# Filler transposes on the TensorEngine during load, attention-start and FFN-start waits, to hold the PE clock up

A Trainium2 kernel in raw Bass, reviewed for correctness before it was run.

## The reference

~~~python
import numpy as np
import jax
import jax.numpy as jnp
def _softmax(x, axis=-1):
    return jax.nn.softmax(x, axis=axis)
def _gelu(x):
    return jax.nn.gelu(x, approximate=True)
def _silu(x):
    return jax.nn.silu(x)
def _sigmoid(x):
    return jax.nn.sigmoid(x)
def _layernorm(x, axis=-1, eps=1e-05):
    m = jnp.mean(x, axis=axis, keepdims=True)
    v = jnp.var(x, axis=axis, keepdims=True)
    return (x - m) / jnp.sqrt(v + eps)
def _scatter_add(tgt, idx, src, axis=0):
    return tgt.at[idx].add(src)
def _segment_sum(src, seg, n):
    return jax.ops.segment_sum(src, seg, n)
kernel_name = 'mk_vit_tower_d1_tok_img256_r4_21b163'
def setup_inputs(seed: int=0):
    np.random.seed(seed)
    _w = jnp.asarray
    def _rec_inputs():
        import jax
        import jax.numpy as jnp
        _rk = jax.random.key(seed)
        x = -0.000392918 + 0.999932 * jax.random.normal(jax.random.fold_in(_rk, 1), (8, 1, 128, 512), jnp.float32)
        return x
    x = _rec_inputs()
    def _L0_tok_setup():
        import jax, jax.numpy as jnp
        import numpy as np
        PATCH = 8
        EMBED = 64
        N_MELS = 128
        N_FRAMES = 512
        BATCH = 64
        NUM_PATCHES = N_MELS // PATCH * (N_FRAMES // PATCH)
        key = jax.random.key(seed)
        k1, k2, k3, k4 = jax.random.split(key, 4)
        x = jax.random.normal(k1, (BATCH, 1, N_MELS, N_FRAMES), dtype=jnp.float32)
        W = jax.random.normal(k2, (EMBED, PATCH * PATCH), dtype=jnp.float32) * (1.0 / np.sqrt(PATCH * PATCH))
        b = jax.random.normal(k3, (EMBED,), dtype=jnp.float32) * 0.01
        pos_embed = jax.random.normal(k4, (1, NUM_PATCHES, EMBED), dtype=jnp.float32) * 0.02
        return {'x': x, 'W': W, 'b': b, 'pos_embed': pos_embed}
    _L0_tok_all = _L0_tok_setup()
    _L0_tok_in = {k: v for k, v in _L0_tok_all.items() if k in ('W', 'b', 'pos_embed')}
    del _L0_tok_all
    def _L0_attn_setup():
        import jax, jax.numpy as jnp
        import numpy as np
        NUM_HEADS = 8
        def _to_heads(y, R, C, H, hd):
            y = y.reshape(R, C, H, hd).transpose(0, 2, 1, 3)
            y = jnp.transpose(y, (2, 1, 0, 3)).reshape(1, H, C, R * hd)
            return y
        def _reference_tuple_inner(x, Wq, bq, Wk, bk, Wv, bv):
            R, C, E = x.shape
            H = NUM_HEADS
            hd = E // H
            q = _to_heads(x @ Wq.T + bq, R, C, H, hd)
            k = _to_heads(x @ Wk.T + bk, R, C, H, hd)
            v = _to_heads(x @ Wv.T + bv, R, C, H, hd)
            d = q.shape[-1]
            q = jax.nn.softmax(q, axis=-1)
            k = jax.nn.softmax(k, axis=-2)
            q = q * jnp.asarray(float(d) ** 0.5, dtype=q.dtype)
            attn_weights = jnp.einsum('bhnd,bhmd->bhnm', q, k).sum(0)
            context = jnp.einsum('bhnd,bhne->bhde', k, v)
            out = jnp.einsum('bhnd,bhde->hbne', q, context)
            out = out.reshape(H, C, R, hd)
            out = jnp.transpose(out, (2, 1, 0, 3)).reshape(R, C, E)
            return (out, attn_weights)
        key = jax.random.key(seed)
        ks = jax.random.split(key, 7)
        R, C, E = (16, 512, 64)
        x = jax.random.normal(ks[0], (R, C, E), dtype=jnp.float32)
        s = 0.02
        Wq = jax.random.normal(ks[1], (E, E), dtype=jnp.float32) * s
        bq = jax.random.normal(ks[2], (E,), dtype=jnp.float32) * s
        Wk = jax.random.normal(ks[3], (E, E), dtype=jnp.float32) * s
        bk = jax.random.normal(ks[4], (E,), dtype=jnp.float32) * s
        Wv = jax.random.normal(ks[5], (E, E), dtype=jnp.float32) * s
        bv = jax.random.normal(ks[6], (E,), dtype=jnp.float32) * s
        return {'x': x, 'Wq': Wq, 'bq': bq, 'Wk': Wk, 'bk': bk, 'Wv': Wv, 'bv': bv}
    _L0_attn_all = _L0_attn_setup()
    _L0_attn_in = {k: v for k, v in _L0_attn_all.items() if k in ('Wq', 'bq', 'Wk', 'bk', 'Wv', 'bv')}
    del _L0_attn_all
    def _L0_ffn_setup():
        import jax, jax.numpy as jnp
        import numpy as np
        B, S, D, E, H, K = (4, 1024, 64, 8, 128, 2)
        key = jax.random.key(seed)
        ks = jax.random.split(key, 6)
        x = jax.random.normal(ks[0], (B, S, D), jnp.float32)
        Wg = jax.random.normal(ks[1], (D, E), jnp.float32) * 0.02
        bg = jnp.zeros((E,), jnp.float32)
        W1 = jax.random.normal(ks[2], (E, D, H), jnp.float32) * 0.02
        b1 = jnp.zeros((E, H), jnp.float32)
        W2 = jax.random.normal(ks[3], (E, H, D), jnp.float32) * 0.02
        b2 = jnp.zeros((E, D), jnp.float32)
        return {'x': x, 'Wg': Wg, 'bg': bg, 'W1': W1, 'b1': b1, 'W2': W2, 'b2': b2}
    _L0_ffn_all = _L0_ffn_setup()
    _L0_ffn_in = {k: v for k, v in _L0_ffn_all.items() if k in ('Wg', 'bg', 'W1', 'b1', 'W2', 'b2')}
    del _L0_ffn_all
    return {'x': x, 'L0_tok_W': _L0_tok_in['W'], 'L0_tok_b': _L0_tok_in['b'], 'L0_tok_pos_embed': _L0_tok_in['pos_embed'], 'L0_attn_Wq': _L0_attn_in['Wq'], 'L0_attn_bq': _L0_attn_in['bq'], 'L0_attn_Wk': _L0_attn_in['Wk'], 'L0_attn_bk': _L0_attn_in['bk'], 'L0_attn_Wv': _L0_attn_in['Wv'], 'L0_attn_bv': _L0_attn_in['bv'], 'L0_ffn_Wg': _L0_ffn_in['Wg'], 'L0_ffn_bg': _L0_ffn_in['bg'], 'L0_ffn_W1': _L0_ffn_in['W1'], 'L0_ffn_b1': _L0_ffn_in['b1'], 'L0_ffn_W2': _L0_ffn_in['W2'], 'L0_ffn_b2': _L0_ffn_in['b2']}
def reference(x, L0_tok_W, L0_tok_b, L0_tok_pos_embed, L0_attn_Wq, L0_attn_bq, L0_attn_Wk, L0_attn_bk, L0_attn_Wv, L0_attn_bv, L0_ffn_Wg, L0_ffn_bg, L0_ffn_W1, L0_ffn_b1, L0_ffn_W2, L0_ffn_b2):
    import jax
    import jax.numpy as jnp
    def _L0_tok_ref(x, W, b, pos_embed):
        import jax, jax.numpy as jnp
        import numpy as np
        PATCH = 8
        EMBED = 64
        N_MELS = 128
        N_FRAMES = 512
        BATCH = 64
        NUM_PATCHES = N_MELS // PATCH * (N_FRAMES // PATCH)
        B = x.shape[0]
        mp, fp = (N_MELS // PATCH, N_FRAMES // PATCH)
        xs = x[:, 0]
        patches = xs.reshape(B, mp, PATCH, fp, PATCH).transpose(0, 1, 3, 2, 4).reshape(B, mp * fp, PATCH * PATCH)
        emb = jnp.einsum('bnk,ek->bne', patches, W) + b
        return emb + pos_embed
    def _L0_attn_ref(x, Wq, bq, Wk, bk, Wv, bv):
        import jax, jax.numpy as jnp
        import numpy as np
        NUM_HEADS = 8
        def _to_heads(y, R, C, H, hd):
            y = y.reshape(R, C, H, hd).transpose(0, 2, 1, 3)
            y = jnp.transpose(y, (2, 1, 0, 3)).reshape(1, H, C, R * hd)
            return y
        def _reference_tuple_inner(x, Wq, bq, Wk, bk, Wv, bv):
            R, C, E = x.shape
            H = NUM_HEADS
            hd = E // H
            q = _to_heads(x @ Wq.T + bq, R, C, H, hd)
            k = _to_heads(x @ Wk.T + bk, R, C, H, hd)
            v = _to_heads(x @ Wv.T + bv, R, C, H, hd)
            d = q.shape[-1]
            q = jax.nn.softmax(q, axis=-1)
            k = jax.nn.softmax(k, axis=-2)
            q = q * jnp.asarray(float(d) ** 0.5, dtype=q.dtype)
            attn_weights = jnp.einsum('bhnd,bhmd->bhnm', q, k).sum(0)
            context = jnp.einsum('bhnd,bhne->bhde', k, v)
            out = jnp.einsum('bhnd,bhde->hbne', q, context)
            out = out.reshape(H, C, R, hd)
            out = jnp.transpose(out, (2, 1, 0, 3)).reshape(R, C, E)
            return (out, attn_weights)
        return _reference_tuple_inner(x, Wq, bq, Wk, bk, Wv, bv)[0]
    def _L0_ffn_ref(x, Wg, bg, W1, b1, W2, b2):
        import jax, jax.numpy as jnp
        import numpy as np
        B, S, D, E, H, K = (4, 1024, 64, 8, 128, 2)
        Bv, Sv, Dv = x.shape
        gate_scores = x @ Wg + bg
        _, idx = jax.lax.top_k(gate_scores, K)
        mask = jax.nn.one_hot(idx, E, dtype=x.dtype).sum(axis=-2)
        xf = x.reshape(-1, Dv)
        mf = mask.reshape(-1, E)
        h = jax.nn.gelu(jnp.einsum('td,edh->teh', xf, W1) + b1[None], approximate=False)
        y = jnp.einsum('teh,ehd->ted', h, W2) + b2[None]
        out = jnp.einsum('ted,te->td', y, mf)
        return out.reshape(Bv, Sv, Dv)
    h = _L0_tok_ref(x, L0_tok_W, L0_tok_b, L0_tok_pos_embed)
    h = h + _L0_attn_ref(_layernorm(h, axis=-1), L0_attn_Wq, L0_attn_bq, L0_attn_Wk, L0_attn_bk, L0_attn_Wv, L0_attn_bv)
    h = h + _L0_ffn_ref(_layernorm(h, axis=-1), L0_ffn_Wg, L0_ffn_bg, L0_ffn_W1, L0_ffn_b1, L0_ffn_W2, L0_ffn_b2)
    return h
_drawn_inputs = setup_inputs
def setup_inputs(seed=0):
    import zlib
    import numpy as np
    out = dict(_drawn_inputs(seed))
    spreads = {'L0_ffn_bg': (0.0, 0.1), 'L0_ffn_b1': (0.0, 0.539), 'L0_ffn_b2': (0.0, 0.1)}
    factors = {'L0_tok_b': 3.119,
     'L0_attn_Wq': 8.0,
     'L0_attn_bq': 53.809,
     'L0_attn_Wk': 8.0,
     'L0_attn_bk': 42.011}
    for name, (base, spread) in spreads.items():
        noise = np.random.default_rng([zlib.crc32(name.encode()), seed]).standard_normal(out[name].shape)
        drawn = base * np.exp(spread * noise) if base else spread * noise
        out[name] = jnp.asarray(drawn.astype(out[name].dtype))
    for name, factor in factors.items():
        out[name] = (out[name] * factor).astype(out[name].dtype)
    return out
~~~

## The kernel before

This version passed the check below.

Parts that the change does not touch are left out, as marked.

~~~python
from contextlib import ExitStack
import concourse.bass as bass
from concourse import mybir
F32 = mybir.dt.float32
F32R = mybir.dt.float32r
ALU = mybir.AluOpType
ACT = mybir.ActivationFunctionType
AX = mybir.AxisListType
P = 128
R = 8
C = 1024
E = 64
NH = 8
HD = E // NH
PATCH = 8
ROW = R * E
NX = 8
HID = 128
NG = 16
GT = 4
GW = GT * E
NM = 18
KM = E + NM
EPS = 1e-5
BIG = float(2 ** 100)
FAR = -3.0e38
# ... lines 27 to 34 left out
def kernel_body(nc, x, tok_w, tok_b, pos, wq, bq, wk, bk, wv, bv, wg, bg, w1, b1, w2, b2,
                          c_ident, c_rows, c_coef, c_prio, c_bias, out):
    h_dram = nc.dram_tensor("residual_by_patch", (C, ROW), F32, kind="Internal").ap()
    with ExitStack() as ctx:
        def sb(name, shape, dt=F32):
            return ctx.enter_context(nc.sbuf_tensor(name, shape, dt))
        def sem(name):
            return ctx.enter_context(nc.semaphore(name))
        ident = sb("ident", [P, P])
        w_rows = sb("w_rows", [E, 4, 2, E])
        w_bd = sb("w_bd", [P, 4, P])
# ... lines 46 to 121 left out
        ps = ctx.enter_context(nc.psum_tensor("ps", [P, 8, 512], F32))
# ... lines 123 to 149 left out
        STEPS = range(-2, NH + 1)
# ... lines 151 to 153 left out
        B_EMB, B_K, B_Q, B_V, B_KMAX, B_CTX, B_EQT, B_ATT = range(8)
        B_DOWN, B_T, B_GATE, B_YT = 4, 5, 6, 7
# ... lines 156 to 175 left out
        def _(sp):
            sp.dma_start(ident[:], c_ident).then_inc(ld_ident, 16)
            load_x(sp, 0)
            sp.dma_start(tokb_sb[:], tok_b.partition_broadcast(P)).then_inc(ld_bias, 16)
# ... lines 180 to 283 left out
        def _(act):
# ... lines 285 to 315 left out
            def context_scaled(g):
                act.wait_ge(kinv_ready, g + 1)
                for half in (slice(0, E), slice(E, P)):
                    nc.scalar.activation(ctx_bd[half, g % 2, half], ps[half, B_CTX, 0:E], ACT.Copy,
                                         scale=kinv[half, g % 2:g % 2 + 1]).then_inc(ctx_ready, 1)
            def queries_copy(g):
# ... lines 322 to 380 left out
            mask_copy(0, 0)
            squares(2, 0)
            group(0, 0, first=True)
            with act.Fori(0, 6) as i:
                group(2 * i + 1, 1)
                group(2 * i + 2, 0)
            group(13, 1, norm=False)
            group(14, 0, norm=False)
            group(15, 1, prep=False, norm=False)
        @block.vector
        def _(dve):
            chain = Chain(dve, dve_chain)
            for part in range(2):
                for q in range(2):
                    for fh in (1, 0):
                        regroup_x(dve, nc.vector.tensor_copy, part, fh, q)
            dve.wait_ge(zeroed, 4)
            dve.wait_ge(wt_ps, 1)
            wt = ps[:, 7, 0:4 * E].rearrange("k (w e) -> k w e", w=4)
            nc.vector.tensor_copy(w_bd[0:E, :, 0:E], wt[0:E]).then_inc(wbd_ready, 1)
            nc.vector.tensor_copy(w_bd[E:P, :, E:P], wt[E:P]).then_inc(wbd_ready, 1)
            for t in range(0, 8, 2):
                dve.wait_ge(pt_ps, t + 1)
                dst, src = patches_out(t)
                nc.vector.tensor_copy(dst, src).then_inc(pt_dve, 1)
            def rows(t, g):
                return t[:, g, :].rearrange("c (r e) -> c r e", r=R)
            def embed(g):
                dve.wait_ge(emb_ps, g + 1)
                nc.vector.tensor_tensor(rows(h_sb, g), rows(ps, B_EMB),
                                        posb[:, g, :].unsqueeze(1).to_broadcast([P, R, E]), ALU.add)\
                    .then_inc(h_ready, 1)
                dve.wait_ge(h_ready, g + 1)
                chain.link(nc.vector.tensor_reduce(s1[:, g, :], rows(h_sb, g), AX.X, ALU.add))
                if g < 2:
                    nc.vector.scalar_tensor_tensor(out=rows(xc, g), in0=s1[:, g, :].unsqueeze(2).to_broadcast([P, R, E]),
                                                   scalar=-1.0 / E, in1=rows(h_sb, g), op0=ALU.mult, op1=ALU.add)\
                        .then_inc(xc_ready, 1)
                else:
                    nc.vector.tensor_scalar(mean[:, g, :], s1[:, g, :], 1.0 / E, None, ALU.mult)\
                        .then_inc(mean_ready, 1)
            def variance(g):
                dve.wait_ge(sq_ready, g + 1)
                chain.link(nc.vector.tensor_reduce(s2[:, g, :], rows(sq, g), AX.X, ALU.add))
                nc.vector.tensor_scalar(var[:, g, :], s2[:, g, :], 1.0 / E, EPS, ALU.mult, ALU.add)\
                    .then_inc(var_ready, 1)
            def bank(b):
                return ps[:, b, :].rearrange("c (r h d) -> c r h d", r=R, h=NH)
            def queries_max(g):
                dve.wait_ge(q_ps, g + 1)
                nc.vector.tensor_reduce(qmax[:, g % 2], bank(B_Q).rearrange("c r h d -> c h r d"), AX.XY, ALU.max)\
                    .then_inc(qmax_ready, 1)
            def queries_minus_max(g):
                dve.wait_ge(qmax_ready, g + 1)
                nc.vector.tensor_tensor(qb[:, g % 2], bank(B_Q),
                                        qmax[:, g % 2].unsqueeze(1).unsqueeze(3).to_broadcast([P, R, NH, HD]),
                                        ALU.subtract).then_inc(qsub_done, 1)
            def keys_max_of_h(g):
                dve.wait_ge(k_ps, g + 1)
                nc.vector.tensor_reduce(kmax_h[:, g % 2].rearrange("c (r d) -> c r d", r=R),
                                        bank(B_K).rearrange("c r h d -> c r d h"), AX.X, ALU.max)\
                    .then_inc(kmaxh_ready, 1)
            def keys_max(g):
                dve.wait_ge(kmaxt_ps, g + 1)
                chain.link(nc.vector.tensor_reduce(kmax[:, g % 2:g % 2 + 1], ps[0:E, B_KMAX, 0:P], AX.X, ALU.max))
                nc.vector.tensor_scalar(kdiag[:], ident[0:E, 0:E], kmax[:, g % 2:g % 2 + 1], None, ALU.mult)\
                    .then_inc(kdiag_ready, 1)
            def keys_minus_max(g):
                dve.wait_ge(kmaxb_ready, g + 1)
                nc.vector.tensor_tensor(kb[:, g % 2], bank(B_K),
                                        kmax_all[:].rearrange("c (r d) -> c r d", r=R).unsqueeze(2)
                                        .to_broadcast([P, R, NH, HD]), ALU.subtract).then_inc(ksub_done, 1)
            def keys_inverse(g):
                dve.wait_ge(ctx_ps, g + 1)
                nc.vector.reciprocal(kinv[:, g % 2:g % 2 + 1], ps[:, B_CTX, E:E + 1]).then_inc(kinv_ready, 1)
            def queries_inverse(g):
                dve.wait_ge(eq_ready, g + 1)
                chain.link(nc.vector.tensor_reduce(qsum[:, g % 2], eq[:, g % 2], AX.X, ALU.add))
                nc.vector.reciprocal(qinv[:, g % 2], qsum[:, g % 2]).then_inc(qinv_ready, 1)
            def attended(g):
                dve.wait_ge(att_ps, g + 1)
                dve.wait_ge(qinv_ready, g + 1)
                nc.vector.tensor_tensor(att[:, :, g * HD:(g + 1) * HD].rearrange("a (j r) d -> a j r d", r=R),
                                        ps[:, B_ATT, :].rearrange("c (h r d) -> c h r d", h=NH, r=R),
                                        qinv[:, g % 2].unsqueeze(2).unsqueeze(3).to_broadcast([P, NH, R, HD]),
                                        ALU.mult).then_inc(att_ready, 1)
            dve.wait_ge(posb_ready, 1)
            for s in STEPS:
                at_block(queries_max, s)
                at_block(keys_max_of_h, s)
                at_block(keys_inverse, s - 1)
                at_block(queries_minus_max, s)
                at_block(keys_max, s)
                at_block(embed, s + 2)
                at_block(keys_minus_max, s)
                at_block(attended, s - 1)
                at_block(variance, s + 2)
                at_block(queries_inverse, s)
                if s == -2:
                    dve.wait_ge(bias_rounded, 2)
                    nc.vector.scalar_tensor_tensor(out=bias_rows[:], in0=bias_round[:].bitcast(F32),
                                                   scalar=bias_coef[:, 1:2], in1=bias_part[:],
                                                   op0=ALU.mult, op1=ALU.add).then_inc(biasr_ready, 1)
                if s == 6:
                    dve.wait_ge(rounded, 5)
                    nc.vector.tensor_copy(b2_aug[:, 0:E], b2_round[:, 0:E].bitcast(F32)).then_inc(ffn_w_ready, 1)
                    nc.vector.tensor_tensor(b2_aug[:, E:2 * E], b2_raw[:, E:2 * E], b2_round[:, E:2 * E].bitcast(F32),
                                            ALU.subtract).then_inc(ffn_w_ready, 1)
                    nc.vector.tensor_tensor(wg_hl[:, NX:2 * NX], wg_raw[:], wg_hl[:, 0:NX].bitcast(F32), ALU.subtract)\
                        .then_inc(ffn_w_ready, 1)
            def slab(u):
                return h2[:].rearrange("a j r e -> a (j r) e")[:, bass.ds(u * GT, GT), :]
            def centre(u, p):
                chain.link(nc.vector.tensor_tensor(slab(u), slab(u), att[:, bass.ds(u * GT, GT), :], ALU.add))
                dve.nop(nofuse=True)
                chain.link(nc.vector.tensor_reduce(s1b[:, p], slab(u), AX.X, ALU.add))
                nc.vector.scalar_tensor_tensor(out=xc2[:, p], in0=s1b[:, p].unsqueeze(2).to_broadcast([P, GT, E]),
                                               scalar=-1.0 / E, in1=slab(u), op0=ALU.mult, op1=ALU.add)\
                    .then_inc(xc2_ready, 1)
            def variance2(u, p):
                dve.wait_ge(sq2_ready, u + 1)
                chain.link(nc.vector.tensor_reduce(s2b[:, p], sq2[:, p], AX.X, ALU.add))
                nc.vector.tensor_scalar(var2[:, p], s2b[:, p], 1.0 / E, EPS, ALU.mult, ALU.add)\
                    .then_inc(var2_ready, 1)
            def split_tokens(u, p):
                for odd in range(2):
                    dve.wait_ge(xh_ready, 2 * u + odd + 1)
                    nc.vector.tensor_tensor(tiles(xhl[p][E:P], odd), tiles_ps(odd),
                                            tiles(xhl[p][0:E], odd).bitcast(F32), ALU.subtract).then_inc(xhl_ready, 1)
            def spread(t):
                return t.unsqueeze(2).to_broadcast([P, GT, NX])
            def top_one(scores, b, n):
                chain.link(nc.vector.tensor_reduce(best[:, 2 * n], scores[:], AX.X, ALU.max))
                chain.link(nc.vector.tensor_tensor(hit[:], scores[:], spread(best[:, 2 * n]), ALU.is_equal))
                chain.link(nc.vector.tensor_tensor(hit[:], hit[:], prio[:].unsqueeze(1).to_broadcast([P, GT, NX]),
                                                   ALU.mult))
                chain.link(nc.vector.tensor_reduce(best[:, 2 * n + 1], hit[:], AX.X, ALU.max))
                chain.link(nc.vector.tensor_tensor(pick[:, n], hit[:], spread(best[:, 2 * n + 1]), ALU.is_equal))
            def route(u, p):
                dve.wait_ge(gate_ps, u + 1)
                gates = ps[:, B_GATE, 0:GT * 2 * NX].rearrange("c (t w x) -> c t w x", t=GT, w=2)
                chain.link(nc.vector.tensor_tensor(score[:], gates[:, :, 0], bg_sb[:].unsqueeze(1)
                                                   .to_broadcast([P, GT, NX]), ALU.add))
                chain.link(nc.vector.tensor_tensor(score[:], gates[:, :, 1], score[:], ALU.add))
                top_one(score, p, 0)
                chain.link(nc.vector.scalar_tensor_tensor(out=score2[:], in0=pick[:, 0], scalar=FAR, in1=score[:],
                                                          op0=ALU.mult, op1=ALU.add))
                top_one(score2, p, 1)
                chain.link(nc.vector.tensor_tensor(mask[:, p, :, NX:2 * NX], pick[:, 0], pick[:, 1], ALU.add))
                nc.vector.tensor_scalar(mask[:, p, :, 0:NX], mask[:, p, :, NX:2 * NX], -1.0, 1.0, ALU.mult, ALU.add)\
                    .then_inc(mask_ready, 1)
            def experts_copy(u, p):
                dve.wait_ge(down_ps, 4 * u + 4)
                nc.vector.tensor_copy(ys[:, p], ps[:, B_DOWN, :]).then_inc(ys_ready, 1)
            def result(u, p):
                dve.wait_ge(yt_ps, u + 1)
                yt = ps[:, B_YT, :].rearrange("c (t y) -> c t y", t=GT)
                chain.link(nc.vector.tensor_tensor(osum[:], yt[:, :, 0:E], slab(u), ALU.add))
                nc.vector.tensor_tensor(o_sb[:, u, :].rearrange("a (r e) -> a r e", r=GT), yt[:, :, E:2 * E],
                                        osum[:], ALU.add).then_inc(out_ready, 1)
            def group(u, p, done=True, prep=True, norm=True):
                if prep:
                    if done:
                        dve.wait_ge(up_ps, 4 * u)
                    split_tokens(u + 1, 1 - p)
                if done:
                    experts_copy(u - 1, 1 - p)
                if prep:
                    route(u + 1, 1 - p)
                if norm:
                    centre(u + 3, 1 - p)
                if done:
                    result(u - 1, 1 - p)
                if norm:
                    variance2(u + 3, 1 - p)
            dve.wait_ge(res_in, 16)
            dve.wait_ge(att_ready, NH)
            centre(0, 0)
            variance2(0, 0)
            centre(1, 1)
            variance2(1, 1)
            split_tokens(0, 0)
            route(0, 0)
            centre(2, 0)
            variance2(2, 0)
            group(0, 0, done=False)
            base, before = chain.value, chain.links
            with dve.Fori(0, 6) as i:
                chain.value = base + i * (2 * 18)
                group(2 * i + 1, 1)
                group(2 * i + 2, 0)
                assert chain.links - before == 2 * 18
            chain.value = base + 12 * 18
            group(13, 1, norm=False)
            group(14, 0, norm=False)
            group(15, 1, prep=False, norm=False)
            experts_copy(15, 1)
            result(15, 1)
        @block.tensor
        def _(pe):
            pe.wait_ge(ld_ident, 16)
            pe.wait_ge(ld_w, 16 * 4)
            for n in range(4):
                mm = nc.tensor.transpose(ps[:, 7, n * E:(n + 1) * E],
                                         w_rows[:, n].rearrange("o a e -> o (a e)"), ident[0:E, 0:E])
            mm.then_inc(wt_ps, 1)
            for t in range(8):
                if t % 4 == 0:
                    pe.wait_ge(x_ready[t // 4], 4)
                if t == 7:
                    pe.wait_ge(wbd_ready, 2)
                for f in range(4):
                    mm = nc.tensor.transpose(ps[:, t, f * P:(f + 1) * P], x_pt[:, 4 * t + f].rearrange("m q p w -> m (q p w)"), ident[:])
                mm.then_inc(pt_ps, 1)
            pe.wait_ge(pt_act, 4)
            pe.wait_ge(pt_dve, 4)
            def embed(g):
                if g:
                    pe.wait_ge(h_ready, g)
                    if g >= 2:
                        pe.wait_ge(xnt_ready, g - 1)
                for b in range(4):
                    mm = nc.tensor.matmul(ps[:, B_EMB, :].rearrange("c (q b e) -> c b q e", q=2, b=4)[:, b],
                                          pt[:, b, g, :], w_bd[:, 0, :], start=True, stop=True)
                mm.then_inc(emb_ps, 1)
            def transpose_tokens(g):
                pe.wait_ge(xn_ready, g + 1)
                pe.wait_ge(h_ready, min(g + 2, NH))
                if g:
                    pe.wait_ge(xnt_ready, g)
                for b in range(4):
                    mm = nc.tensor.transpose(ps[:, B_EMB, b * P:(b + 1) * P], xn[:, g, b * P:(b + 1) * P], ident[:])
                mm.then_inc(xnt_ps, 1)
            def project(g, bank, n, done):
                nc.tensor.matmul(ps[:, bank, :], bias_sel[:],
                                 bias_rows[:, n - 1, :].unsqueeze(1).to_broadcast([P, R, E]),
                                 start=True, stop=False, skip_group_check=True)
                for b in range(4):
                    mm = nc.tensor.matmul(ps[:, bank, b * P:(b + 1) * P], xnt[:, g, b, :], w_bd[:, n, :],
                                          start=False, stop=(b == 3), skip_group_check=True)
                mm.then_inc(done, 1)
            def project_queries(g):
                pe.wait_ge(xnt_ready, g + 1)
                if g:
                    pe.wait_ge(qsub_done, g)
                project(g, B_Q, 1, q_ps)
            def project_keys(g):
                if g:
                    pe.wait_ge(ksub_done, g)
                project(g, B_K, 2, k_ps)
            def project_values(g):
                if g:
                    pe.wait_ge(vb_ready, g)
                project(g, B_V, 3, v_ps)
            def keys_max(g):
                pe.wait_ge(kmaxh_ready, g + 1)
                if g:
                    pe.wait_ge(kmaxb_ready, g)
                nc.tensor.transpose(ps[0:E, B_KMAX, 0:P], kmax_h[:, g % 2], ident[:]).then_inc(kmaxt_ps, 1)
            def keys_max_spread(g):
                pe.wait_ge(kdiag_ready, g + 1)
                nc.tensor.matmul(ps[:, B_KMAX, P:P + E], ones_row[:], kdiag[:], start=True, stop=True)\
                    .then_inc(kmaxb_ps, 1)
            def transpose_queries(g):
                pe.wait_ge(eq_ready, g + 1)
                if g:
                    pe.wait_ge(eqt_ready, g)
                for n in range(4):
                    mm = nc.tensor.transpose(ps[:, B_EQT, n * P:(n + 1) * P],
                                             eq[:, g % 2, 2 * n:2 * n + 2, :].rearrange("c h f -> c (h f)"), ident[:])
                mm.then_inc(eqt_ps, 1)
            def context(g):
                pe.wait_ge(ek_ready, g + 1)
                pe.wait_ge(vb_ready, g + 1)
                if g:
                    pe.wait_ge(ctx_ready, 2 * g)
                for h in range(NH):
                    for half in range(2):
                        mm = nc.tensor.matmul(ps[half * E:(half + 1) * E, B_CTX, 0:E + 1], ek[:, g % 2, h, :],
                                              vb[:, g % 2, h, :], start=(h == 0), stop=(h == NH - 1))
                mm.then_inc(ctx_ps, 1)
            def attend(g):
                pe.wait_ge(eqt_ready, g + 1)
                pe.wait_ge(ctx_ready, 2 * (g + 1))
                if g:
                    pe.wait_ge(att_ready, g)
                for n in range(4):
                    mm = nc.tensor.matmul(ps[:, B_ATT, n * P:(n + 1) * P], eqt[:, g % 2, n, :], ctx_bd[:, g % 2, :],
                                          start=True, stop=True)
                mm.then_inc(att_ps, 1)
            for s in STEPS:
                if s == 0:
                    pe.wait_ge(biasr_ready, 1)
                    pe.wait_ge(zeroed, 10)
                at_block(project_queries, s)
                at_block(project_keys, s)
                at_block(context, s - 1)
                at_block(keys_max, s)
                at_block(embed, s + 2)
                at_block(project_values, s)
                at_block(keys_max_spread, s)
                at_block(transpose_tokens, s + 1)
                at_block(attend, s - 1)
                at_block(transpose_queries, s)
            def transpose2(u, p):
                pe.wait_ge(xn2_ready, u + 1)
                pe.nop(nofuse=True)
                for t in range(2):
                    mm = nc.tensor.transpose(ps[:, B_T, t * P:(t + 1) * P],
                                             xn2[:, p, 2 * t:2 * t + 2, :].rearrange("a t e -> a (t e)"), ident[:])
                mm.then_inc(xt_ps, 1)
            def gate(u, p):
                pe.wait_ge(xhl_ready, 2 * u + 2)
                for t in range(GT):
                    mm = nc.tensor.matmul(ps[:, B_GATE, t * 2 * NX:(t + 1) * 2 * NX], xhl[p][:, t * P:(t + 1) * P],
                                          wg_hl[:], start=True, stop=True)
                mm.then_inc(gate_ps, 1)
            def transpose_mask(u, p):
                pe.wait_ge(mask_ready, u + 1)
                nc.tensor.transpose(ps[:, B_GATE, 0:P], mask[:, p].rearrange("a t m -> a (t m)"), ident[:])\
                    .then_inc(mask_ps, 1)
            def up(u, p, pair, wait_bank=True):
                if wait_bank:
                    pe.wait_ge(hid_ready, 4 * u + pair - 1)
                for k in range(2):
                    e = 2 * pair + k
                    bank = 2 * (pair % 2) + k
                    nc.tensor.matmul(ps[:, bank, :], w1_hh[:, e, :], xhl[p][:], start=True, stop=False)
                    mm = nc.tensor.matmul(ps[:, bank, :], w_aug[:, e * HID:(e + 1) * HID], xm[p][:],
                                          start=False, stop=True)
                mm.then_inc(up_ps, 1)
            def down(u, pair):
                pe.wait_ge(hid_ready, 4 * u + pair + 1)
                for k in range(2):
                    mm = nc.tensor.matmul(ps[k * E:(k + 1) * E, B_DOWN, :], w2_sb[:, 2 * pair + k, :],
                                          hid[:, pair % 2, k, :], start=False, stop=(pair == 3),
                                          skip_group_check=True)
                mm.then_inc(down_ps, 1)
            def down_bias(u, p):
                nc.tensor.matmul(ps[:, B_DOWN, :], b2_aug[:], xm[p][:], start=True, stop=False,
                                 skip_group_check=True)
            def transpose_result(u, p):
                pe.wait_ge(ys_ready, u + 1)
                for t in range(GT):
                    mm = nc.tensor.transpose(ps[:, B_YT, t * P:(t + 1) * P], ys[:, p, t * P:(t + 1) * P], ident[:])
                mm.then_inc(yt_ps, 1)
            def group(u, p, first=False, prep=True):
                if prep:
                    pe.wait_ge(xhl_ready, 2 * u + 2)
                    transpose2(u + 1, 1 - p)
                pe.wait_ge(xmx_ready, u + 1)
                pe.wait_ge(xmm_ready, u + 1)
                up(u, p, 0, not first)
                if not first:
                    down(u - 1, 3)
                if prep:
                    gate(u + 1, 1 - p)
                up(u, p, 1, not first)
                if not first:
                    pe.wait_ge(ys_ready, u)
                down_bias(u, p)
                down(u, 0)
                up(u, p, 2)
                down(u, 1)
                if not first:
                    transpose_result(u - 1, 1 - p)
                if prep:
                    transpose_mask(u + 1, 1 - p)
                up(u, p, 3)
                down(u, 2)
            pe.wait_ge(att_ready, NH)
            pe.wait_ge(ffn_w_ready, 4)
            transpose2(0, 0)
            gate(0, 0)
            transpose_mask(0, 0)
            group(0, 0, first=True)
            with pe.Fori(0, 6) as i:
                group(2 * i + 1, 1)
                group(2 * i + 2, 0)
            group(13, 1)
            group(14, 0)
            group(15, 1, prep=False)
            down(15, 3)
            transpose_result(15, 1)
_INS = ['x', 'L0_tok_W', 'L0_tok_b', 'L0_tok_pos_embed', 'L0_attn_Wq', 'L0_attn_bq', 'L0_attn_Wk', 'L0_attn_bk',
        'L0_attn_Wv', 'L0_attn_bv', 'L0_ffn_Wg', 'L0_ffn_bg', 'L0_ffn_W1', 'L0_ffn_b1', 'L0_ffn_W2', 'L0_ffn_b2']
def _constants(np):
    rows = np.zeros((16, NX, HID), np.float32)
    for e in range(NX):
        rows[e, e, :] = -BIG
    coef = np.zeros((KM, 2), np.float32)
    coef[0:E] = (1.0, -1.0)
    coef[E:E + 16] = (1.0, 0.0)
    coef[E + 16] = (0.0, 1.0)
    coef[E + 17] = (1.0, -1.0)
    prio = np.tile(np.arange(NX, 0, -1, dtype=np.float32), (P, 1))
    bias = np.zeros((P, 2), np.float32)
    bias[0] = (0.0, 1.0)
    bias[1] = (1.0, -1.0)
    return {"ident": np.eye(P, dtype=np.float32), "rows": rows.reshape(16, NX * HID), "coef": coef, "prio": prio, "bias": bias}
def kernel(**inputs):
    import numpy as _np
    import concourse.bacc as _bacc
    from concourse import mybir as _mybir
    from concourse.bass_utils import run_bass_kernel_spmd as _run
    nc = _bacc.Bacc("TRN2", target_bir_lowering=False, num_devices=1)
    arrays, args = {}, []
    for name in _INS:
        a = _np.ascontiguousarray(inputs[name])
        arrays[f"in_{name}_dram"] = a
        args.append(nc.dram_tensor(f"in_{name}_dram", a.shape, _mybir.dt.from_np(a.dtype), kind="ExternalInput").ap())
    for name, a in _constants(_np).items():
        arrays[f"const_{name}_dram"] = a
        args.append(nc.dram_tensor(f"const_{name}_dram", a.shape, _mybir.dt.from_np(a.dtype), kind="ExternalInput").ap())
    args.append(nc.dram_tensor("out_0_dram", (R, C, E), _mybir.dt.float32, kind="ExternalOutput").ap())
    kernel_body(nc, *args)
    r = _run(nc, [arrays], core_ids=[0])
    return r.results[0]["out_0_dram"]
~~~

## The change

The PE clock falls to half rate when the array sits idle, so the kernel fills its known waits with throwaway work. A helper `keep_clock(n, bank)` issues `n` fp32 transposes of the identity into columns 384:512 of a PSUM bank that holds nothing needed there. It is called while weights and patches load, between the first embeddings, and around the hand-over from attention to the FFN. No semaphore is added, and no result is read from the filler columns.

~~~diff
--- before.py
+++ after.py
@@ -577,15 +577,21 @@
             experts_copy(15, 1)
             result(15, 1)
         @block.tensor
         def _(pe):
+            def keep_clock(n, bank):
+                for _ in range(n):
+                    nc.tensor.transpose(ps[:, bank, 384:512], ident[:], ident[:])
             pe.wait_ge(ld_ident, 16)
+            keep_clock(20, 7)
             pe.wait_ge(ld_w, 16 * 4)
             for n in range(4):
                 mm = nc.tensor.transpose(ps[:, 7, n * E:(n + 1) * E],
                                          w_rows[:, n].rearrange("o a e -> o (a e)"), ident[0:E, 0:E])
             mm.then_inc(wt_ps, 1)
             for t in range(8):
+                if t == 0:
+                    keep_clock(8, 7)
                 if t % 4 == 0:
                     pe.wait_ge(x_ready[t // 4], 4)
                 if t == 7:
                     pe.wait_ge(wbd_ready, 2)
@@ -676,8 +682,10 @@
                 at_block(project_keys, s)
                 at_block(context, s - 1)
                 at_block(keys_max, s)
                 at_block(embed, s + 2)
+                if s == -1:
+                    keep_clock(30, B_CTX)
                 at_block(project_values, s)
                 at_block(keys_max_spread, s)
                 at_block(transpose_tokens, s + 1)
                 at_block(attend, s - 1)
@@ -747,12 +755,15 @@
                 if prep:
                     transpose_mask(u + 1, 1 - p)
                 up(u, p, 3)
                 down(u, 2)
+            keep_clock(44, B_CTX)
             pe.wait_ge(att_ready, NH)
             pe.wait_ge(ffn_w_ready, 4)
             transpose2(0, 0)
+            keep_clock(8, B_YT)
             gate(0, 0)
+            keep_clock(28, B_YT)
             transpose_mask(0, 0)
             group(0, 0, first=True)
             with pe.Fori(0, 6) as i:
                 group(2 * i + 1, 1)
~~~

## The check

The check is the build for the chip, then a run in the instruction-level simulator with its race detector on. The run must end, and the outputs must be finite and agree with the reference within bounds. The ways it can end:

A. it passes
B. a data race: two accesses to the same memory (SBUF, PSUM or DRAM) that nothing orders, a PSUM bank conflict among them
C. a semaphore race: a wait that different increments can meet, or an increment or clear that is not ordered with a wait and can change what the wait sees
D. deadlock or hang: instructions wait on each other for ever, whether the build finds the cycle, the simulator stops, or the run times out
E. NaN or inf turns up in an output or on the way
F. wrong values: finite, but they differ from the reference by more than the check allows
G. a read of memory that was never written or still holds another tile's data, or an access out of bounds
H. the build refuses the kernel: no space, an operand or instruction that the hardware rules do not allow, or a check of the builder such as low-precision accumulation
I. the chip stops the program with an error

## The review, before the run

**Build and operands.** `nc.tensor.transpose(ps[:, bank, 384:512], ident[:], ident[:])` writes 128 fp32 columns on 128 partitions, inside one 512-column bank. Both inputs are `ident`, loaded before `pe.wait_ge(ld_ident, 16)` passes. The dtypes match the existing transposes.

**Semaphores.** The helper neither increments nor waits. Every count (`wt_ps`, `pt_ps`, `xt_ps`, `gate_ps`, `mask_ps`) is unchanged and no call lies inside a `Fori`. A new deadlock or semaphore race has no source.

**Values.** PE writes land in issue order, and real work later overwrites any filler columns it needs. A filler may clear written-bits over its bank, but none is issued inside an open accumulation group. `context` opens with `start=(h == 0)`, and the `project` groups use banks 1 to 3. No reader uses 384:512 before a real write.

**Each call, by bank:**

- `keep_clock(20, 7)`: first PE work, and nothing shown has touched bank 7. Safe.
- `keep_clock(30, B_CTX)` at `s == -1`: bank 5 last held patch tile t=5. `pe.wait_ge(pt_act, 4)` and `pe.wait_ge(pt_dve, 4)` close those reads. `context(0)` comes only at s=1. Safe.
- `keep_clock(44, B_CTX)`: `attend(7)` at s=8 already waited `ctx_ready >= 16`. ACT's scaled copies are therefore done, and so is DVE's `keys_inverse(7)`, which they wait for. The next user is PE's own `transpose2(0, 0)`. Safe.
- `keep_clock(8, B_YT)` and `keep_clock(28, B_YT)`: bank 7 was `B_ATT`. `pe.wait_ge(att_ready, NH)` precedes both, so `attended(7)` has finished reading. The next reader is DVE `result(0)`, after a real `yt_ps`. Safe.
- `keep_clock(8, 7)` at `t == 0`: **not closed**.

**The doubtful place.** The four weight transposes write bank 7, columns 0:256, and end with `mm.then_inc(wt_ps, 1)`. That releases DVE, which waits `dve.wait_ge(wt_ps, 1)` and then copies `wt[0:E]` and `wt[E:P]` out of `ps[:, 7, 0:4 * E]`.

PE does not wait for those copies. It goes straight on to eight transposes into `ps[:, 7, 384:512]`, on all 128 partitions. The only wait protecting those reads is `pe.wait_ge(wbd_ready, 2)`, and it stands at `t == 7`, long after the fillers. DVE's other waits before the copy, on the x loads and `zeroed`, do not depend on these fillers. The order is absent in both directions.

The bytes are disjoint: 0:256 is read and 384:512 is written. Values therefore survive if only bytes count. But the Trainium skill's "PSUM — Partial Sum Buffer" page says TensorE writing and VectorE reading one bank and quadrant together collide even at disjoint columns. Here the bank is the same and all four quadrants are shared.

The old code kept to this rule wherever its lines are shown. `keys_max` waits `kmaxb_ready` before writing columns 0:128 of a bank whose other columns ACT reads. `transpose_mask` waits for `mask_ready` before touching the gate bank.

**Does it show?** DVE regroups both halves of x before reading `wt`, so in time the fillers may well be over first. A detector that judges order by semaphores at bank granularity reports it anyway. One that compares bytes, or only actual overlap in time, lets it through. That is the main uncertainty. Moving the fillers before the weight transposes, or using bank 0, would close it.

**Least trust:** `keep_clock(8, 7)` under `if t == 0`.

Chances: A 0.34, B 0.60, C 0.01, D 0.01, E 0.005, F 0.01, G 0.005, H 0.01, I 0.01.

Forecast: B

## The result

The version failed with a data race.

~~~text
PsumBankConflict: PSUM bank conflict (core 0): DVE READ(ps) and the earlier PE WRITE(ps) both use PSUM bank 7, partitions 0-31, and nothing orders them: the earlier instruction is PE instruction #32 and engine DVE is only synchronized with PE instructions through #24. Two engines may not access one 2048-byte PSUM bank within the same 32-partition quadrant at the same time, reads included and whether or not their bytes overlap (here partitions 0-127 on PE and 0-63 on DVE): the bank is one single-ported RAM per partition and the hardware does not arbitrate. On trn2 the NEFF runs to completion and NRT reports TRAINIUM_NC_ERROR_TYPE_PSUM_COLLISION (NRT_EXEC_COMPLETED_WITH_ERR, code 1004), a colliding read can return corrupted data and a colliding Activation or DVE write is mostly dropped; measured for every pairing of a PE write, an Activation read or write and a DVE read or write in one block, clean across quadrants and across banks. Order the two with a semaphore wait, or put them on different banks. (neuron-cc's scheduler fences such pairs, in a pass concourse does not run; Tile serializes the accesses to each PSUM bank.)
Prior Instruction I-1421 :  PE Matmult out=[dt.float32@ps_set+3968:[[4096, 128], [1, 128]]] in=[dt.float32@ident_set:[[128, 128], [1, 128]], dt.float32@ident_set:[[128, 128], [1, 128]]] start_tensor_calc=True stop_tensor_calc=True is_transpose=True tile_size=(128, 128) tile_position=(0, 0) 
Current Instruction I-654 : DVE TensorCopy wait:S[wt_ps]>=1 out=[dt.float32@w_bd_set:[[512, 64], [128, 4], [1, 64]]] in=[dt.float32@ps_set+3584:[[4096, 64], [1, 256]]]  update:S[wbd_ready]++1
~~~

## The repair

A later version passed the same check. Against the failing version:

~~~diff
--- before.py
+++ after.py
@@ -584,19 +584,19 @@
             pe.wait_ge(ld_ident, 16)
             keep_clock(20, 7)
             pe.wait_ge(ld_w, 16 * 4)
             for n in range(4):
                 mm = nc.tensor.transpose(ps[:, 7, n * E:(n + 1) * E],
                                          w_rows[:, n].rearrange("o a e -> o (a e)"), ident[0:E, 0:E])
             mm.then_inc(wt_ps, 1)
             for t in range(8):
                 if t == 0:
-                    keep_clock(8, 7)
+                    keep_clock(8, 0)
                 if t % 4 == 0:
                     pe.wait_ge(x_ready[t // 4], 4)
                 if t == 7:
                     pe.wait_ge(wbd_ready, 2)
                 for f in range(4):
                     mm = nc.tensor.transpose(ps[:, t, f * P:(f + 1) * P], x_pt[:, 4 * t + f].rearrange("m q p w -> m (q p w)"), ident[:])
                 mm.then_inc(pt_ps, 1)
             pe.wait_ge(pt_act, 4)
             pe.wait_ge(pt_dve, 4)
~~~

## Why

**The lines.** The four weight transposes write `ps[:, 7, n * E:(n + 1) * E]`, and the last one releases DVE with `mm.then_inc(wt_ps, 1)`. On the first trip through the following `for t in range(8)`, the change adds `keep_clock(8, 7)` under `if t == 0`. Those eight transposes write `ps[:, 7, 384:512]`, in the same bank. No PE wait stands between the increment and the fillers.

On DVE, `dve.wait_ge(wt_ps, 1)` is followed by two copies that read `ps[:, 7, 0:4 * E]`. DVE signals their end with `wbd_ready`, but PE waits for that only at `t == 7`. So nothing orders the fillers with the copies in either direction.

**The message, counted.** PE issues 20 fillers in `keep_clock(20, 7)`, then 4 weight transposes. That makes 24 instructions, and the 24th carries the `wt_ps` increment. This is the point DVE is "only synchronized with PE instructions through".

The eight new fillers are 25 to 32, so "PE instruction #32" is the last of them. Its address agrees: bank 7 starts at 7 × 512 = 3584, and 3584 + 384 = 3968, the printed `ps_set+3968`. The DVE side reads `ps_set+3584`, 64 partitions by 256 elements, and increments `wbd_ready`: that is the copy of `wt[0:E]`.

The bytes are disjoint, columns 0:256 against 384:512. The tool states that overlap of bytes does not matter, because one bank is a single-ported RAM per partition. The copy of `wt[E:P]` has the same exposure on the other quadrants; no report on it is printed.

**The repair.** `keep_clock(8, 0)` moves the fillers to bank 0. There the next shown user is PE itself, whose `t = 0` patch transposes overwrite all 512 columns, in issue order. Patch tiles are released to readers by `pt_ps`, which comes after those writes. Bank 7 is again left alone by PE until `t == 7`, which waits `wbd_ready` for 2.

This is a cure and not a silenced check: these fillers and the DVE copies no longer share a bank, and the version passed.

**Lines with no part in it.** `keep_clock(20, 7)` also writes bank 7, but it precedes the weight transposes, so `wt_ps` covers it. The calls on `B_CTX` and on `B_YT` are unchanged in the version that passed.

**Not settled.** The tool calls the PE write earlier in the simulated order. It does not say that the accesses overlapped in time, and no timing of either engine is printed.

## On a chip

Yes, it can do harm where the fillers and the copy overlap in time: the Trainium skill's "PSUM — Partial Sum Buffer" page reports that a TensorE write and a VectorE read in one bank and quadrant raise a collision error even at disjoint columns, and that the reader mostly gets wrong data. Here that reader fills `w_bd`, the weights for the embedding and the q, k and v projections. Whether the two do overlap on a chip depends on how late DVE reaches the copy, and nothing shown measures that.

## The review in hindsight

The review was right in letter, place and cause. The deciding step was to ask of each filler call who else may still be in that bank, and for `keep_clock(8, 7)` to find that "PE does not wait for those copies" and that `wbd_ready` is waited for only at `t == 7`. It then applied the bank-and-quadrant rule, where a check by columns would have let the call through. Its suggestion of bank 0 is the repair that passed.

It left 0.34 on a pass because a detector might compare bytes or actual overlap. The run settles that: the tool reported a pair with disjoint bytes and judged it by what DVE was synchronized with.

One support was weaker than it reads. The remark that `keys_max` protects columns ACT reads rests on ACT code that is left out above, so it was inference. The verdict did not need it.

## What to carry to other kernels

When filler or warm-up matmuls are added, treat each as a real PSUM write. List every engine that may still be reading or writing that bank in those quadrants, and find the wait that ends each such access before the filler. Disjoint columns are no protection. Look hardest just after an increment that releases a reader: work placed there on the producing engine can run beside that reader. Moving it before the increment's producer or to another bank are places to try; check the new place by the same list, and check that no accumulation group is open in that bank and that later users of the bank are ordered after the filler.
